# A change to a kernel

A Trainium2 kernel in raw Bass. Each change is traced through the code before it is run; then its result is given, and at the end why.

## The inputs

The reference program's inputs, by name, type and shape:

~~~text
L0_attn_x: float32 [16, 256, 128]
L0_attn_w_qkv: float32 [128, 384]
L0_attn_w_out: float32 [128, 128]
L0_attn_b_out: float32 [128]
L0_attn_proj: float32 [16, 8, 32]
L0_ffn_router_w: float32 [8, 128]
L0_ffn_router_b: float32 [8]
L0_ffn_temperature: float32 [1]
L0_ffn_wg: float32 [8, 128, 256]
L0_ffn_wp: float32 [8, 128, 256]
L0_ffn_wo: float32 [8, 256, 128]
~~~

## The kernel

This version passes the check below. Parts that the changes do not touch are left out, as marked.

~~~python
from contextlib import ExitStack
import concourse.bass as bass
from concourse import mybir
F32 = mybir.dt.float32
I32 = mybir.dt.int32
ALU = mybir.AluOpType
ACT = mybir.ActivationFunctionType
AX_X = mybir.AxisListType.X
P = 128
LN_EPS = 1e-5
DEN_EPS = 1e-6
GATE_EPS = 1e-8
SINKHORN_ITERS = 3
SQRT_TABLE = "sqrt_and_others"
EXP_LN_TABLE = "natural_log_exp_and_others"
F32R = mybir.dt.float32r
def build_program(nc, x, wqT, wkT, wv, w_out, b_out, proj, router_wT, router_b, temperature, w_expert, out):
    D = wv.shape[0]
    NT = x.shape[1] // D
    NB = NT // 2
    HEADS, F = 16, proj.shape[1]
    HD = D // HEADS
    E = router_wT.shape[1]
    FF = w_expert.shape[2] // 3
    FC = FF // P
    FEAT = HEADS * F
    CH = FEAT // P
    HC = HEADS // CH
    VC = HC * HD
    AUG = VC + HC
    TOPK = 2
    ST = 256
    SLOT_TILES = (NT * P * TOPK - E) // ST + E
    GROUP = 4
    NG = NT // GROUP
    RING = 8
    BY_ACT = 2
    ROUTED = 2
    SPLIT = ROUTED + 1
    LOWS = 2 + NB - SPLIT
    LINKS = 8
    EARLY = 8
    slots_x = nc.dram_tensor("slots_x", [SLOT_TILES * ST, D], F32, kind="Internal").ap()
    slots_y = nc.dram_tensor("slots_y", [SLOT_TILES * ST, D], F32, kind="Internal").ap()
    with ExitStack() as ctx:
        def sb(name, shape, dt=F32):
            return ctx.enter_context(nc.sbuf_tensor(name, shape, dt))
        def sem(name):
            return ctx.enter_context(nc.semaphore(name))
        ident = sb("ident", [P, P])
        ones = sb("ones", [P, P])
        earlier = sb("earlier", [P, P])
# ... lines 53 to 63 left out
        wqT_sb, wkT_sb, wv_sb, w_out_sb = (sb(n, [P, D]) for n in ("wqT_sb", "wkT_sb", "wv_sb", "w_out_sb"))
        b_out_sb = sb("b_out_sb", [P, D])
        proj_sb = sb("proj_sb", [P, F])
        proj_diag = sb("proj_diag", [P, HEADS, F])
# ... lines 68 to 70 left out
        router_b_sb = sb("router_b_sb", [P, E])
        temp_sb = sb("temp_sb", [P, 1])
        temp_lim = sb("temp_lim", [P, 1])
        inv_temp = sb("inv_temp", [P, 1])
# ... lines 75 to 91 left out
        W = NT * E
        scores = sb("scores", [P, W])
        row_max, row_sum, row_ln = (sb(n, [P, NT]) for n in ("row_max", "row_sum", "row_ln"))
        row_shift, row_exp, row_log = (sb(n, [P, W]) for n in ("row_shift", "row_exp", "row_log"))
# ... lines 96 to 109 left out
        slot_i = [sb(f"slot_i{k}", [P, NT], I32) for k in range(TOPK)]
        past = sb("past", [P, SLOT_TILES, E])
        expert_f = sb("expert_f", [P, SLOT_TILES])
        expert_i = sb("expert_i", [P, SLOT_TILES], I32)
        w_tile = [sb(f"w_tile{i}", [P, 3 * FF]) for i in range(4)]
        x_tile = [sb(f"x_tile{i}", [P, 2, D]) for i in range(2)]
        xT_tile = [sb(f"xT_tile{i}", [P, ST]) for i in range(2)]
        gate_act = [sb(f"gate_act{i}", [P, FC * ST]) for i in range(2)]
        hidden = [sb(f"hidden{i}", [P, FC, ST]) for i in range(2)]
        y_tile = [sb(f"y_tile{i}", [P, 2, D]) for i in range(2)]
        y_back = sb("y_back", [P, RING, TOPK, D])
        bank = [ctx.enter_context(nc.psum_tensor(f"bank{i}", [P, 512], F32)) for i in range(8)]
        V_BANK, Z_BANK, QT_BANK, KV_BANK, ROUTE_BANK = 0, 1, 5, 6, 7
        ND = CH * AUG
        x_landed = [sem(f"x_landed{g}") for g in range(NG)]
        weights_landed, zeros_landed = sem("weights_landed"), sem("zeros_landed")
        zeros_set, consts_set, ident_set, chunk_mask_set = (
            sem(n) for n in ("zeros_set", "consts_set", "ident_set", "chunk_mask_set"))
        stats_done, moments_done, std_done, rstd_done, shift_done = (
            sem(n) for n in ("stats_done", "moments_done", "std_done", "rstd_done", "shift_done"))
        xn_by_dve, xn_by_act, high_ready, low_ready = (
            sem(n) for n in ("xn_by_dve", "xn_by_act", "high_ready", "low_ready"))
        xnT_ready, xnT_copied, scores_ready, base_added = (
            sem(n) for n in ("xnT_ready", "xnT_copied", "scores_ready", "base_added"))
        diag_ready, w_feat_ready, w_feat_copied = sem("diag_ready"), sem("w_feat_ready"), sem("w_feat_copied")
        xT_staged = [sem(f"xT_staged{i}") for i in range(2)]
        z_ready, z_negmax, z_shifted, feat_ready = (
            sem(n) for n in ("z_ready", "z_negmax", "z_shifted", "feat_ready"))
        v_ready, v_copied, kv_ready, kv_masked = (sem(n) for n in ("v_ready", "v_copied", "kv_ready", "kv_masked"))
        qT_ready, qT_copied, nd_ready, den_step, att_ready = (
            sem(n) for n in ("qT_ready", "qT_copied", "nd_ready", "den_step", "att_ready"))
        attT_ready, attT_copied, proj_ready, acc_added = (
            sem(n) for n in ("attT_ready", "attT_copied", "proj_ready", "acc_added"))
        route_step = sem("route_step")
        row_shifted, row_exped, row_summed, row_lned, row_normed = (
            sem(n) for n in ("row_shifted", "row_exped", "row_summed", "row_lned", "row_normed"))
        cols_in, col_maxed, col_summed, col_lned, col_normed, rows_in = (
            sem(n) for n in ("cols_in", "col_maxed", "col_summed", "col_lned", "col_normed", "rows_in"))
        gates_exped, mask_ready, counts_ready, slots_ready, experts_ready = (
            sem(n) for n in ("gates_exped", "mask_ready", "counts_ready", "slots_ready", "experts_ready"))
        scattered = sem("scattered")
        w_landed = [sem(f"w_landed{i}") for i in range(4)]
        rows_landed = [sem(f"rows_landed{i}") for i in range(2)]
        y_stored = [sem(f"y_stored{i}") for i in range(2)]
        xT_ready, xT_copied, up_ready, relu_done, hidden_ready, y_ready, y_copied = (
            sem(n) for n in ("xT_ready", "xT_copied", "up_ready", "relu_done", "hidden_ready", "y_ready", "y_copied"))
        gathered = [sem(f"gathered{i}") for i in range(RING)]
        row_added = [sem(f"row{k}_added") for k in range(TOPK)]
        out_stored = sem("out_stored")
        N_WEIGHTS = 9
        def routing_tile(j):
            return (j % 2) * NB + j // 2
        def by_tile(t):
            return t[:, :].rearrange("p (i e) -> p i e", e=E)
        def wide(t, n):
            return t[:, :].unsqueeze(2).broadcast_to([P, t.shape[1], n])
        def over_tiles(t, n):
            return t[:, :].unsqueeze(1).broadcast_to([P, n, t.shape[1]])
        def late(v, n):
            return not isinstance(v, int) or v >= n
        def attend_early(engine, step):
            step(-1, -1, 1, back=False, tail=False, route=True)
            step(0, 0, 0, tail=False, route=True)
            for b in range(1, ROUTED):
                step(b, b // 2, b % 2, route=True)
            with engine.Fori(ROUTED // 2, EARLY // 2 - 1) as i:
                step(2 * i, i, 0)
                step(2 * i + 1, i, 1)
            step(EARLY - 2, EARLY // 2 - 1, 0)
            step(EARLY - 1, EARLY // 2 - 1, 1, front=False)
            step(EARLY, EARLY // 2, 0, front=False, back=False)
        def attend_late(step):
            for b in range(EARLY - 1, NB + 1):
                step(b, b // 2, b % 2, front=b + 1 < NB, back=EARLY <= b < NB, tail=b > EARLY)
        def ahead(n, q, r):
            return 4 * q + r + n, q + (r + n) // 4, (r + n) % 4
        def exists(k):
            return not isinstance(k, int) or k < SLOT_TILES
        def experts(engine, step):
            for k in range(4):
                step(k // 4, k % 4)
            last = (SLOT_TILES - 4) // 4
            with engine.Fori(1, last) as q:
                for r in range(4):
                    step(q, r)
            for k in range(4 * last, SLOT_TILES):
                step(k // 4, k % 4)
        block = ctx.enter_context(nc.Block())
        @block.sync
        def _(sp):
# ... lines 200 to 203 left out
            for dst, src in ((wv_sb[:, :], wv), (w_out_sb[:, :], w_out), (b_out_sb[:, :], b_out.broadcast_to([P, D])),
                             (router_b_sb[:, :], router_b.broadcast_to([P, E])),
                             (temp_sb[:, :], temperature.broadcast_to([P, 1]))):
                sp.dma_start(dst, src).then_inc(weights_landed, 16)
            sp.wait_ge(zeros_set, 1)
            ZR = ST * SLOT_TILES // P
            for r in range(0, ZR, 2):
                rows = slots_x.rearrange("(p r) d -> p (r d)", p=P)
                sp.dma_start(rows[:, r * D:(r + 2) * D], zeros[:, :]).then_inc(zeros_landed, 16)
            def stage(f_half, par):
                f = 2 * f_half + par
                sp.wait_ge(z_ready, 4 * (f - 1))
                sp.wait_ge(v_ready, f - 1)
                cols = bass.ds(f * (2 * P), 2 * P)
                sp.dma_start(xT_stage[par][:, :], xnT[:, cols]).then_inc(xT_staged[par], 16)
                sp.dma_start(xT_parts_stage[par][:, :, :].bitcast(F32), xnT_parts[:, :, cols].bitcast(F32))\
                    .then_inc(xT_staged[par], 16)
            sp.wait_ge(xnT_copied, NG)
            sp.wait_ge(low_ready, LOWS)
            with sp.Fori(ROUTED // 2, EARLY // 2 - 1) as i:
# ... lines 224 to 228 left out
            def load_rows(k, q, r):
                if late(k, 2):
                    sp.wait_ge(xT_ready, k - 1)
                sp.dma_start(x_tile[r % 2][:, :, :],
                             xs[bass.ds(k, 1), :, :, :].rearrange("a p t d -> (a p) t d"))\
                    .then_inc(rows_landed[r % 2], 16)
            def load_weights(k, q, r):
                sp.reg_load(expert_reg, expert_i[0:1, bass.ds(k, 1)])
                e = bass.ds(sp.snap(expert_reg, min_val=0, max_val=E - 1), 1)
                if late(k, 4):
                    sp.wait_ge(y_ready, k - 3)
                sp.dma_start(w_tile[r][:, :], w_expert[e, :, :].rearrange("a p n -> (a p) n"))\
                    .then_inc(w_landed[r], 16)
            def store_tile(k, q, r):
                sp.wait_ge(y_copied, k + 1)
                sp.dma_start(ys[bass.ds(k, 1), :, :, :].rearrange("a p t d -> (a p) t d"),
                             y_tile[r % 2][:, :, :]).then_inc(y_stored[r % 2], 16)
            def expert_step(q, r):
                weights, rows = ahead(3, q, r), ahead(4, q, r)
                if exists(weights[0]) and late(weights[0], 4):
                    load_weights(*weights)
                if exists(rows[0]):
                    load_rows(*rows)
                store_tile(*ahead(0, q, r))
# ... lines 253 to 259 left out
            for g in range(NG):
# ... lines 261 to 263 left out
                sp.dma_start(out[:, cols], acc[:, g * GROUP:(g + 1) * GROUP, :].rearrange("p j d -> p (j d)"))\
                    .then_inc(out_stored, 16)
            sp.wait_ge(out_stored, 16 * NG)
        @block.gpsimd
        def _(pool):
            pool.memset(zeros[:, :], 0.0).then_inc(zeros_set, 1)
            pool.memset(ident[:, :], 0.0).then_inc(zeros_set, 1)
            pool.memset(eps_tile[:, :], LN_EPS).then_inc(consts_set, 1)
            pool.memset(ones[:, :], 1.0).then_inc(consts_set, 1)
            pool.memset(head_of_row[:, :], 1.0).then_inc(zeros_set, 1)
            pool.memset(earlier[:, :], 1.0).then_inc(zeros_set, 1)
            pool.memset(scan_keep[:, :, :], 1.0).then_inc(zeros_set, 1)
            for i in range(2):
                pool.memset(v_aug[i][:, :, :, VC:AUG], 1.0).then_inc(consts_set, 1)
            pool.wait_ge(zeros_set, 5)
            pool.affine_select(out=ident[:, :], in_=ident[:, :], compare_op=ALU.not_equal, fill=1.0, base=0,
# ... lines 280 to 282 left out
            pool.affine_select(out=earlier[:, :], in_=earlier[:, :], compare_op=ALU.is_ge, fill=0.0, base=-1,
                               pattern=[[1, P]], channel_multiplier=-1).then_inc(consts_set, 1)
            pool.wait_ge(zeros_set, 6)
            pool.affine_select(out=head_of_row[:, :], in_=head_of_row[:, :], compare_op=ALU.is_ge, fill=0.0,
                               base=HD - 1, pattern=[[HD, HEADS]], channel_multiplier=-1).then_inc(ident_set, 1)
            pool.memset(scan_keep[:, :, 0:1], 0.0).then_inc(consts_set, 1)
            pool.iota(rank_of_expert[:, :], pattern=[[-1, E]], base=E, channel_multiplier=0,
                      allow_small_or_imprecise_dtypes=True).then_inc(consts_set, 1)
            pool.iota(tile_number[:, :, :], pattern=[[1, SLOT_TILES], [0, E]], base=0, channel_multiplier=0,
                      allow_small_or_imprecise_dtypes=True).then_inc(consts_set, 1)
            pool.wait_ge(weights_landed, 16 * N_WEIGHTS)
            for g in range(NG):
                tiles = acc[:, g * GROUP:(g + 1) * GROUP, :]
                pool.wait_ge(xn_by_dve, g + 1)
                pool.wait_ge(xn_by_act, g + 1)
                pool.tensor_tensor(tiles, tiles, xn[:, g * GROUP:(g + 1) * GROUP, :], ALU.add)\
                    .then_inc(base_added, 1)
                pool.wait_ge(base_added, 2 * g + 1)
                pool.tensor_tensor(tiles, tiles, over_tiles(b_out_sb, GROUP), ALU.add).then_inc(base_added, 1)
            for n in range(2):
                pool.wait_ge(high_ready, n + 1)
# ... lines 304 to 312 left out
            pool.wait_ge(slots_ready, TOPK)
            pool.wait_ge(zeros_landed, 16 * (ST * SLOT_TILES // P // 2))
            for j in range(NT):
                i = routing_tile(j)
                for k in range(TOPK):
                    pool.indirect_dma_start(slots_x, bass.IndirectOffsetOnAxis(slot_i[k][:, i:i + 1], 0),
                                            xn[:, j, :], None).then_inc(scattered, 16)
            pool.wait_ge(y_stored[0], 16 * ((SLOT_TILES + 1) // 2))
            pool.wait_ge(y_stored[1], 16 * (SLOT_TILES // 2))
            for j in range(NT):
                i = routing_tile(j)
                if j >= RING:
                    pool.wait_ge(row_added[1], j - RING + 1)
                for k in range(TOPK):
                    pool.indirect_dma_start(y_back[:, j % RING, k, :], None, slots_y,
                                            bass.IndirectOffsetOnAxis(slot_i[k][:, i:i + 1], 0))\
                        .then_inc(gathered[j % RING], 16)
            for r in range(RING):
                pool.wait_ge(gathered[r], 16 * TOPK * (NT // RING))
        CONSTS = 8
        @block.tensor
        def _(pe):
            pe.wait_ge(weights_landed, 16 * N_WEIGHTS)
            pe.wait_ge(diag_ready, 1)
            diag = proj_diag[:, :, :].rearrange("p h f -> p (h f)")
            pe.matmul(bank[2][:, :], wkT_sb[:, :], diag, start=True, stop=True).then_inc(w_feat_ready, 1)
            pe.matmul(bank[3][:, :], wqT_sb[:, :], diag, start=True, stop=True).then_inc(w_feat_ready, 1)
            def transposes(g):
                if g >= 2:
                    pe.wait_ge(xnT_copied, g - 1)
                pe.wait_ge(xn_by_dve, g + 1)
                pe.wait_ge(xn_by_act, g + 1)
                for t in range(GROUP):
                    mm = pe.transpose(bank[g % 2][:, t * P:(t + 1) * P], xn[:, g * GROUP + t, :], ident[:, :])
                mm.then_inc(xnT_ready, 1)
            def router(g):
                pe.wait_ge(xnT_copied, g + 1)
                for t in range(GROUP):
                    j = g * GROUP + t
                    i = routing_tile(j)
                    mm = pe.matmul(bank[ROUTE_BANK][:, i * E:(i + 1) * E], xnT[:, j * P:(j + 1) * P],
                                   router_sb[:, :], start=True, stop=True)
                mm.then_inc(scores_ready, 1)
            pe.wait_ge(ident_set, 1)
            for g in range(NG + 1):
                if g < NG:
                    transposes(g)
                if g >= 1:
                    router(g - 1)
            def xT(f, par, half):
                if isinstance(f, int):
                    return xnT[:, (2 * f + half) * P:(2 * f + half + 1) * P]
                return xT_stage[par][:, half * P:(half + 1) * P]
            def xT_part(f, par, half, part):
                if isinstance(f, int):
                    return xnT_parts[:, part, (2 * f + half) * P:(2 * f + half + 1) * P]
                return xT_parts_stage[par][:, part, half * P:(half + 1) * P]
            def z(n, f, f_half, par):
                if n == 0 and not isinstance(f, int):
                    pe.wait_ge(xT_staged[par], 32 * (f_half + par - ROUTED // 2))
                if late(f, 1):
                    pe.wait_ge(z_shifted, 4 * f + n - 3)
                if not late(f, SPLIT):
                    pe.matmul(bank[Z_BANK + n][:, :], xT(f, par, n % 2), w_feat[:, n // 2, :],
                              start=True, stop=True).then_inc(z_ready, 1)
                    return
                pe.wait_ge(low_ready, LOWS)
                for x_part, w_part in ((0, 0), (0, 1), (1, 0)):
                    mm = pe.matmul(bank[Z_BANK + n][:, :], xT_part(f, par, n % 2, x_part),
                                   w_feat_parts[:, w_part, n // 2, :],
                                   start=(x_part + w_part == 0), stop=(x_part == 1))
                mm.then_inc(z_ready, 1)
            def v(f, par):
                if late(f, 1):
                    pe.wait_ge(v_copied, f)
                for h in range(2):
                    mm = pe.matmul(bank[V_BANK][:, h * P:(h + 1) * P], xT(f, par, h),
                                   wv_sb[:, :], start=True, stop=True)
                mm.then_inc(v_ready, 1)
            def kv(b, par):
                pe.wait_ge(feat_ready, 4 * b + 2)
                pe.wait_ge(v_copied, b + 1)
                if late(b, 1):
                    pe.wait_ge(att_ready, b)
                if isinstance(b, int) and b == EARLY:
                    pe.wait_ge(y_copied, SLOT_TILES)
                for c in range(CH):
                    for h in range(2):
                        mm = pe.matmul(bank[KV_BANK][:, c * AUG:(c + 1) * AUG], feat[par][h][:, c * P:(c + 1) * P],
                                       v_aug[par][:, h, c, :], start=(h == 0), stop=(h == 1))
                mm.then_inc(kv_ready, 1)
            def qT(h, b, par):
                pe.wait_ge(feat_ready, 4 * b + 3 + h)
                if h == 1:
                    pe.wait_ge(qT_copied, 2 * b + 1)
                elif late(b, 2):
                    pe.wait_ge(acc_added, b - 1)
                for c in range(CH):
                    mm = pe.transpose(bank[QT_BANK][:, c * P:(c + 1) * P],
                                      feat[par][2 + h][:, c * P:(c + 1) * P], ident[:, :])
                mm.then_inc(qT_ready, 1)
            def numden(b, par):
                pe.wait_ge(qT_copied, 2 * b + 2)
                pe.wait_ge(kv_masked, b + 1)
                for h in range(2):
                    for c in range(CH):
                        at = ND + (h * CH + c) * AUG
                        mm = pe.matmul(bank[KV_BANK][:, at:at + AUG], qT_sb[h][:, c * P:(c + 1) * P],
                                       kv_sb[par][:, c, :], start=True, stop=True)
                mm.then_inc(nd_ready, 1)
            def attention_T(b):
                pe.wait_ge(att_ready, b + 1)
                for h in range(2):
                    mm = pe.transpose(bank[V_BANK][:, (2 + h) * P:(3 + h) * P], att[:, h * P:(h + 1) * P],
                                      ident[:, :])
                mm.then_inc(attT_ready, 1)
            def project(b, last):
                pe.wait_ge(attT_copied, b + 1)
                if not last:
                    pe.wait_ge(qT_copied, 2 * b + 4)
                for h in range(2):
                    mm = pe.matmul(bank[QT_BANK][:, h * P:(h + 1) * P], attT[:, h * P:(h + 1) * P],
                                   w_out_sb[:, :], start=True, stop=True)
                mm.then_inc(proj_ready, 1)
            def route_link(n):
                part = n % 5
                if n >= 5 * SINKHORN_ITERS:
                    if n == 5 * SINKHORN_ITERS + 1:
                        pe.wait_ge(mask_ready, 1)
                        pe.matmul(bank[ROUTE_BANK][:, 0:W], earlier[:, :], mask[:, :], start=True, stop=True)
                        pe.matmul(bank[ROUTE_BANK][:, W:2 * W], ones[:, :], mask[:, :], start=True, stop=True)\
                            .then_inc(counts_ready, 1)
                elif part == 2:
                    pe.wait_ge(row_normed, n // 5 + 1)
                    for h in range(2):
                        mm = pe.transpose(bank[ROUTE_BANK][:, h * P:(h + 1) * P], row_log[:, h * P:(h + 1) * P],
                                          ident[:, :])
                    mm.then_inc(cols_in, 1)
                elif part == 4:
                    pe.wait_ge(col_normed, n // 5 + 1)
                    for h in range(2):
                        mm = pe.transpose(bank[ROUTE_BANK][:, W + h * P:W + (h + 1) * P],
                                          col_log[:, h * P:(h + 1) * P], ident[:, :])
                    mm.then_inc(rows_in, 1)
            def step(b, b_half, par, front=True, back=True, tail=True, route=False):
                f, f_half, f_par = b + 1, b_half + par, 1 - par
                link = LINKS * f if route else None
                if front:
                    z(0, f, f_half, f_par)
                if route and link >= 1:
                    route_link(link - 1)
                if front:
                    z(1, f, f_half, f_par)
                if route:
                    for n in range(3):
                        route_link(link + n)
                    z(2, f, f_half, f_par)
                if front:
                    v(f, f_par)
                if back:
                    kv(b, par)
                if tail:
                    attention_T(b - 1)
                if back:
                    qT(0, b, par)
                if route:
                    route_link(link + 3)
                    route_link(link + 4)
                    z(3, f, f_half, f_par)
                elif front:
                    z(2, f, f_half, f_par)
                if back:
                    qT(1, b, par)
                if route:
                    route_link(link + 5)
                    route_link(link + 6)
                elif front:
                    z(3, f, f_half, f_par)
                if tail:
                    project(b - 1, last=not back)
                if back:
                    numden(b, par)
            pe.wait_ge(w_feat_copied, 2)
            attend_early(pe, step)
            def rows_T(k, q, r):
                pe.wait_ge(rows_landed[r % 2], 16 * (2 * q + r // 2 + 1))
                if late(k, 2):
                    pe.wait_ge(xT_copied, k - 1)
                for t in range(2):
                    mm = pe.transpose(bank[r % 2][:, t * P:(t + 1) * P], x_tile[r % 2][:, t, :], ident[:, :])
                mm.then_inc(xT_ready, 1)
            def up(k, q, r):
                pe.wait_ge(xT_copied, k + 1)
                pe.wait_ge(w_landed[r], 16 * (q + 1))
                if late(k, 2):
                    pe.wait_ge(hidden_ready, k - 1)
                for half in range(2):
                    for c in range(FC):
                        at = half * FF + c * P
                        mm = pe.matmul(bank[2 + 2 * half + r % 2][:, c * ST:(c + 1) * ST], w_tile[r][:, at:at + P],
                                       xT_tile[r % 2][:, :], start=True, stop=True)
                    mm.then_inc(up_ready, 1)
            def down(k, q, r):
                pe.wait_ge(hidden_ready, k + 1)
                if late(k, 2):
                    pe.wait_ge(y_copied, k - 1)
                for t in range(2):
                    for c in range(FC):
                        at = 2 * FF + c * D
                        mm = pe.matmul(bank[6 + r % 2][:, t * D:(t + 1) * D], hidden[r % 2][:, c, t * P:(t + 1) * P],
                                       w_tile[r][:, at:at + D], start=(c == 0), stop=(c == FC - 1))
                mm.then_inc(y_ready, 1)
            def expert_step(q, r):
                if exists(ahead(2, q, r)[0]):
                    rows_T(*ahead(2, q, r))
                if exists(ahead(1, q, r)[0]):
                    up(*ahead(1, q, r))
                down(*ahead(0, q, r))
            pe.wait_ge(acc_added, EARLY)
            rows_T(0, 0, 0)
            rows_T(1, 0, 1)
            up(0, 0, 0)
            experts(pe, expert_step)
            attend_late(step)
        @block.scalar
        def _(act):
            act.preload_act_table_set(SQRT_TABLE)
            for dst, src in ((router_sb[:, :], router_wT), (proj_sb[:, :], proj), (wkT_sb[:, :], wkT),
                             (wqT_sb[:, :], wqT)):
                act.dma_start(dst, src).then_inc(weights_landed, 16)
            act.wait_ge(consts_set, CONSTS)
            def root(g):
                act.wait_ge(moments_done, g + 1)
                tiles = slice(g * GROUP, (g + 1) * GROUP)
                act.activation(std[:, tiles], moments[:, tiles, 1], ACT.Sqrt, bias=eps_tile[:, :])\
                    .then_inc(std_done, 1)
            def normalise(g):
                act.wait_ge(shift_done, g + 1)
                for j in range((g + 1) * GROUP - BY_ACT, (g + 1) * GROUP):
                    ins = act.activation(xn[:, j, :], acc[:, j, :], ACT.Identity, bias=shift[:, j:j + 1],
                                         scale=rstd[:, j:j + 1])
                ins.then_inc(xn_by_act, 1)
            def copy_xnT(g):
                act.wait_ge(xnT_ready, g + 1)
                act.copy(xnT[:, g * GROUP * P:(g + 1) * GROUP * P], bank[g % 2][:, :]).then_inc(xnT_copied, 1)
            for g in range(NG + 2):
                if g < NG:
                    root(g)
                if 1 <= g <= NG:
                    normalise(g - 1)
                if g >= 2:
                    copy_xnT(g - 2)
                if g == 3:
                    for n in range(2):
                        act.wait_ge(w_feat_ready, n + 1)
                        act.copy(w_feat[:, n, :], bank[2 + n][:, :]).then_inc(w_feat_copied, 1)
            act.preload_act_table_set(EXP_LN_TABLE)
            def features(n, f, par):
                act.wait_ge(z_shifted, 4 * f + n + 1)
                if late(f, 2):
                    if n < 2:
                        act.wait_ge(kv_ready, f - 1)
                    else:
                        act.wait_ge(qT_ready, 2 * f - 4 + n - 1)
                act.activation(feat[par][n][:, :], z_sb[n][:, :], ACT.Exp).then_inc(feat_ready, 1)
            def copy_v(f, par):
                act.wait_ge(v_ready, f + 1)
                if late(f, 2):
                    act.wait_ge(kv_ready, f - 1)
                act.copy(v_aug[par][:, :, :, 0:VC], bank[V_BANK][:, 0:2 * P]
                         .rearrange("p (h c v) -> p h c v", h=2, c=CH)).then_inc(v_copied, 1)
            def copy_qT(h, b):
                act.wait_ge(qT_ready, 2 * b + h + 1)
                if late(b, 1):
                    act.wait_ge(nd_ready, b)
                act.copy(qT_sb[h][:, :], bank[QT_BANK][:, :]).then_inc(qT_copied, 1)
            def copy_attT(b):
                act.wait_ge(attT_ready, b + 1)
                if late(b, 1):
                    act.wait_ge(proj_ready, b)
                act.copy(attT[:, :], bank[V_BANK][:, 2 * P:4 * P]).then_inc(attT_copied, 1)
            def route_link(n):
                it, part = n // 5, n % 5
                if n == 5 * SINKHORN_ITERS:
                    act.wait_ge(rows_in, SINKHORN_ITERS)
                    act.activation(gate_exp[:, :], bank[ROUTE_BANK][:, W:2 * W], ACT.Exp).then_inc(gates_exped, 1)
                elif n < 5 * SINKHORN_ITERS:
                    if part == 0:
                        act.wait_ge(row_shifted, it + 1)
                        act.activation(row_exp[:, :], row_shift[:, :], ACT.Exp).then_inc(row_exped, 1)
                    elif part == 1:
                        act.wait_ge(row_summed, it + 1)
                        act.activation(row_ln[:, :], row_sum[:, :], ACT.Ln).then_inc(row_lned, 1)
                    elif part == 3:
                        act.wait_ge(col_maxed, it + 1)
                        act.activation(col_exp[:, :], bank[ROUTE_BANK][:, 0:W], ACT.Exp, bias=col_negmax[:, :],
                                       accum_out=col_sum[:, :]).then_inc(col_summed, 1)
                        act.wait_ge(col_summed, it + 1)
                        act.activation(col_ln[:, :], col_sum[:, :], ACT.Ln).then_inc(col_lned, 1)
            def step(b, b_half, par, front=True, back=True, tail=True, route=False):
                f, f_par = b + 1, 1 - par
                link = LINKS * f if route else None
                def links(*slots):
                    for n in slots:
                        if route:
                            route_link(link + n)
# ... lines 619 to 642 left out
            def copy_xT(k, q, r):
                act.wait_ge(xT_ready, k + 1)
                if late(k, 2):
                    act.wait_ge(up_ready, 2 * k - 2)
                act.copy(xT_tile[r % 2][:, :], bank[r % 2][:, 0:ST]).then_inc(xT_copied, 1)
            def relu(k, q, r):
                act.wait_ge(up_ready, 2 * k + 1)
                if late(k, 2):
                    act.wait_ge(hidden_ready, k - 1)
                act.activation(gate_act[r % 2][:, :], bank[2 + r % 2][:, :], ACT.Relu).then_inc(relu_done, 1)
            def expert_step(q, r):
                if exists(ahead(2, q, r)[0]):
                    copy_xT(*ahead(2, q, r))
                if exists(ahead(1, q, r)[0]):
                    relu(*ahead(1, q, r))
# ... lines 658 to 663 left out
        def _(dve):
# ... lines 665 to 670 left out
            def statistics(g):
                dve.wait_ge(x_landed[g], 16)
                for t in range(GROUP):
                    ins = dve.bn_stats(stats[:, g * GROUP + t, :], acc[:, g * GROUP + t, :])
                ins.then_inc(stats_done, 1)
                dve.wait_ge(stats_done, g + 1)
                for t in range(GROUP):
                    ins = dve.bn_aggr(moments[:, g * GROUP + t, :], stats[:, g * GROUP + t, :])
                ins.then_inc(moments_done, 1)
            def normalise(g):
                tiles = slice(g * GROUP, (g + 1) * GROUP)
                dve.wait_ge(std_done, g + 1)
                dve.reciprocal(rstd[:, tiles], std[:, tiles]).then_inc(rstd_done, 1)
                dve.wait_ge(rstd_done, g + 1)
                dve.scalar_tensor_tensor(shift[:, tiles], moments[:, tiles, 0], -1.0, rstd[:, tiles],
                                         ALU.mult, ALU.mult).then_inc(shift_done, 1)
                for t in range(GROUP - BY_ACT):
                    j = g * GROUP + t
                    ins = dve.tensor_scalar(xn[:, j, :], acc[:, j, :], moments[:, j, 0:1], rstd[:, j:j + 1],
                                            ALU.subtract, ALU.mult)
                ins.then_inc(xn_by_dve, 1)
            for g in range(NG + 1):
                if g < NG:
                    statistics(g)
                if g >= 1:
                    normalise(g - 1)
                if g == 1:
                    dve.wait_ge(weights_landed, 16 * N_WEIGHTS)
                    dve.wait_ge(ident_set, 2)
                    dve.tensor_tensor(proj_diag[:, :, :], over_tiles(proj_sb, HEADS), wide(head_of_row, F), ALU.mult)\
                        .then_inc(diag_ready, 1)
            def z(n, f, link=None):
                args = bank[Z_BANK + n][:, :].rearrange("p (h f) -> p h f", f=F)
                dve.wait_ge(z_ready, 4 * f + n + 1)
                dve.tensor_reduce(neg_max[n][:, :], args, AX_X, ALU.max, negate=True).then_inc(z_negmax, 1)
                if link is not None:
                    route_link(link + 2 * n)
                dve.wait_ge(z_negmax, 4 * f + n + 1)
                if late(f, 1):
                    dve.wait_ge(feat_ready, 4 * f + n - 3)
                dve.tensor_tensor(z_sb[n][:, :].rearrange("p (h f) -> p h f", f=F), args, wide(neg_max[n], F), ALU.add)\
                    .then_inc(z_shifted, 1)
                if link is not None:
                    route_link(link + 2 * n + 1)
            def mask_kv(b, par):
                dve.wait_ge(kv_ready, b + 1)
                if late(b, 2):
                    dve.wait_ge(nd_ready, b - 1)
                dve.tensor_tensor(kv_sb[par][:, :, :], bank[KV_BANK][:, 0:CH * AUG].rearrange("p (c a) -> p c a", c=CH),
                                  over_tiles(chunk_mask, CH), ALU.mult).then_inc(kv_masked, 1)
            def divide(b):
                nd = bank[KV_BANK][:, ND:ND + 2 * CH * AUG].rearrange("p (c a) -> p c a", a=AUG)
                dve.wait_ge(nd_ready, b + 1)
                dve.tensor_scalar(den[:, :, :], nd[:, :, VC:AUG], DEN_EPS, None, ALU.add).then_inc(den_step, 1)
                dve.wait_ge(den_step, 2 * b + 1)
                dve.reciprocal(inv_den[:, :, :], den[:, :, :]).then_inc(den_step, 1)
# ... lines 727 to 729 left out
                dve.tensor_tensor(att[:, :].rearrange("p (c m d) -> p c m d", c=2 * CH, m=HC),
                                  nd[:, :, 0:VC].rearrange("p c (m d) -> p c m d", m=HC),
                                  inv_den[:, :, :].unsqueeze(3).broadcast_to([P, 2 * CH, HC, HD]), ALU.mult)\
                    .then_inc(att_ready, 1)
            def add_projection(b):
                dve.wait_ge(proj_ready, b + 1)
                if not late(b, 1):
                    dve.wait_ge(base_added, 2 * NG)
                tiles = acc[:, bass.ds(2 * b, 2), :]
                dve.tensor_tensor(tiles, bank[QT_BANK][:, 0:2 * P].rearrange("p (t d) -> p t d", t=2), tiles, ALU.add)\
                    .then_inc(acc_added, 1)
            def combine(g, k):
                if k == 0:
                    dve.wait_ge(acc_added, min((g + 1) * GROUP // 2, EARLY + g - 1))
                for j in range(g * GROUP, (g + 1) * GROUP):
                    if k == 0:
                        dve.wait_ge(gathered[j % RING], 16 * TOPK * (j // RING + 1))
                    else:
                        dve.wait_ge(row_added[0], j + 1)
                    i = routing_tile(j)
                    dve.scalar_tensor_tensor(acc[:, j, :], y_back[:, j % RING, k, :], weight[k][:, i:i + 1],
                                             acc[:, j, :], ALU.mult, ALU.add).then_inc(row_added[k], 1)
            own = [0]
            def settle(ins):
                own[0] += 1
                ins.then_inc(route_step, 1)
                dve.wait_ge(route_step, own[0])
            def choose(k, values):
                settle(dve.tensor_reduce(top[k][:, :], by_tile(values), AX_X, ALU.max))
                settle(dve.tensor_tensor(by_tile(is_best), by_tile(values), wide(top[k], E), ALU.is_equal))
                settle(dve.tensor_tensor(by_tile(ranked), by_tile(is_best), over_tiles(rank_of_expert, NT), ALU.mult))
                settle(dve.tensor_reduce(best_rank[:, :], by_tile(ranked), AX_X, ALU.max))
                settle(dve.tensor_tensor(by_tile(chosen[k]), by_tile(ranked), wide(best_rank, E), ALU.is_equal))
            def route_link(n):
                it, part = n // 5, n % 5
                if n < 5 * SINKHORN_ITERS:
                    if part == 0:
                        if it == 0:
                            src = scores[:, :]
                        else:
                            dve.wait_ge(rows_in, it)
                            src = bank[ROUTE_BANK][:, W:2 * W]
                        src = src.rearrange("p (i e) -> p i e", e=E)
                        settle(dve.tensor_reduce(row_max[:, :], src, AX_X, ALU.max))
                        dve.tensor_tensor(by_tile(row_shift), src, wide(row_max, E), ALU.subtract)\
                            .then_inc(row_shifted, 1)
                    elif part == 1:
                        dve.wait_ge(row_exped, it + 1)
                        dve.tensor_reduce(row_sum[:, :], by_tile(row_exp), AX_X, ALU.add).then_inc(row_summed, 1)
                    elif part == 2:
                        dve.wait_ge(row_lned, it + 1)
                        dve.tensor_tensor(by_tile(row_log), by_tile(row_shift), wide(row_ln, E), ALU.subtract)\
                            .then_inc(row_normed, 1)
                    elif part == 3:
                        dve.wait_ge(cols_in, it + 1)
                        dve.tensor_reduce(col_negmax[:, :], bank[ROUTE_BANK][:, 0:W], AX_X, ALU.max, negate=True)\
                            .then_inc(col_maxed, 1)
                    elif part == 4:
                        dve.wait_ge(col_lned, it + 1)
                        dve.tensor_scalar(col_log[:, :], bank[ROUTE_BANK][:, 0:W], col_negmax[:, :], col_ln[:, :],
                                          ALU.add, ALU.subtract).then_inc(col_normed, 1)
                elif n == 5 * SINKHORN_ITERS:
                    dve.wait_ge(gates_exped, 1)
                    settle(dve.tensor_reduce(gate_sum[:, :], by_tile(gate_exp), AX_X, ALU.add))
                    settle(dve.tensor_scalar(gate_sum[:, :], gate_sum[:, :], GATE_EPS, None, ALU.add))
                    settle(dve.reciprocal(gate_inv[:, :], gate_sum[:, :]))
                    settle(dve.tensor_tensor(by_tile(gates), by_tile(gate_exp), wide(gate_inv, E), ALU.mult))
                    choose(0, gates)
                elif n == 5 * SINKHORN_ITERS + 1:
                    settle(dve.scalar_tensor_tensor(rest[:, :], chosen[0][:, :], -4.0, gates[:, :], ALU.mult, ALU.add))
                    choose(1, rest)
                    dve.tensor_tensor(mask[:, :], chosen[0][:, :], chosen[1][:, :], ALU.add).then_inc(mask_ready, 1)
                elif n == 5 * SINKHORN_ITERS + 2:
                    place()
                elif n == 5 * SINKHORN_ITERS + 3:
                    settle(dve.tensor_tensor(top_sum[:, :], top[0][:, :], top[1][:, :], ALU.add))
                    settle(dve.tensor_scalar(top_sum[:, :], top_sum[:, :], GATE_EPS, None, ALU.add))
                    settle(dve.reciprocal(top_inv[:, :], top_sum[:, :]))
                    for k in range(TOPK):
                        settle(dve.tensor_tensor(weight[k][:, :], top[k][:, :], top_inv[:, :], ALU.mult))
            def place():
# ... lines 811 to 827 left out
                for k in range(TOPK):
                    settle(dve.tensor_tensor(picked[k][:, :], chosen[k][:, :], position[:, :], ALU.mult))
                    settle(dve.tensor_reduce(slot_f[k][:, :], by_tile(picked[k]), AX_X, ALU.add))
                    dve.tensor_copy(slot_i[k][:, :], slot_f[k][:, :]).then_inc(slots_ready, 1)
                settle(dve.tensor_tensor(past[:, :, :], tile_number[:, :, :], over_tiles(tiles_end, SLOT_TILES), ALU.is_ge))
                settle(dve.tensor_reduce(expert_f[:, :], past[:, :, :], AX_X, ALU.add))
                dve.tensor_scalar(expert_i[:, :], expert_f[:, :], float(E - 1), None, ALU.min).then_inc(experts_ready, 1)
            def step(b, b_half, par, front=True, back=True, tail=True, route=False, group=None):
                f = b + 1
                link = LINKS * f if route else None
                if tail:
                    divide(b - 1)
                if front:
                    z(0, f, link)
                    z(1, f, link)
                if back:
                    mask_kv(b, par)
                if group is not None:
                    combine(group, 0)
                if front:
                    z(2, f, link)
                if group is not None:
                    combine(group, 1)
                if front:
                    z(3, f, link)
                if tail:
                    if group is not None:
                        dve.wait_ge(row_added[TOPK - 1], (group + 1) * GROUP)
                    add_projection(b - 1)
            def high(whole, part):
                dve.tensor_copy(part, whole).then_inc(high_ready, 1)
            for n in range(2):
                dve.wait_ge(w_feat_copied, n + 1)
                high(w_feat[:, n, :], w_feat_parts[:, 0, n, :])
            for lo, hi in ((SPLIT * 2 * P, (NG - 1) * GROUP * P), ((NG - 1) * GROUP * P, NT * P)):
                dve.wait_ge(xnT_copied, hi // (GROUP * P))
                high(xnT[:, lo:hi], xnT_parts[:, 0, lo:hi])
            dve.wait_ge(chunk_mask_set, 1 + 2 * HC)
            dve.wait_ge(consts_set, CONSTS)
            settle(dve.tensor_scalar(temp_lim[:, :], temp_sb[:, :], 0.1, None, ALU.max))
            settle(dve.reciprocal(inv_temp[:, :], temp_lim[:, :]))
            dve.wait_ge(scores_ready, NG)
            settle(dve.tensor_tensor(by_tile(scores), bank[ROUTE_BANK][:, 0:W].rearrange("p (i e) -> p i e", e=E),
                                     over_tiles(router_b_sb, NT), ALU.add))
            settle(dve.tensor_scalar(scores[:, :], scores[:, :], inv_temp[:, :], None, ALU.mult))
            attend_early(dve, step)
            def multiply(k, q, r):
                dve.wait_ge(relu_done, k + 1)
                dve.wait_ge(up_ready, 2 * k + 2)
                if late(k, 2):
                    dve.wait_ge(y_ready, k - 1)
                dve.tensor_tensor(hidden[r % 2][:, :, :].rearrange("p c s -> p (c s)"), bank[4 + r % 2][:, :],
                                  gate_act[r % 2][:, :], ALU.mult).then_inc(hidden_ready, 1)
            def copy_y(k, q, r):
                dve.wait_ge(y_ready, k + 1)
                if late(k, 2):
                    dve.wait_ge(y_stored[r % 2], 16 * (2 * q + r // 2))
                dve.tensor_copy(y_tile[r % 2][:, :, :].rearrange("p t d -> p (t d)"), bank[6 + r % 2][:, 0:2 * D])\
                    .then_inc(y_copied, 1)
            def expert_step(q, r):
                if exists(ahead(1, q, r)[0]):
                    multiply(*ahead(1, q, r))
                copy_y(*ahead(0, q, r))
            multiply(0, 0, 0)
            experts(dve, expert_step)
            def late_step(b, b_half, par, front, back, tail):
                group = b - EARLY if EARLY <= b < EARLY + NG else None
                step(b, b_half, par, front=front, back=back, tail=tail, group=group)
            attend_late(late_step)
            for g in range(NB + 1 - EARLY, NG):
                combine(g, 0)
                combine(g, 1)
def kernel(L0_attn_x, L0_attn_w_qkv, L0_attn_w_out, L0_attn_b_out, L0_attn_proj, L0_ffn_router_w, L0_ffn_router_b,
# ... lines 901 to 905 left out
    B, T, D = x.shape
    NT = B * T // P
    w_qkv = np.asarray(L0_attn_w_qkv)
    wg, wp, wo = (np.asarray(a) for a in (L0_ffn_wg, L0_ffn_wp, L0_ffn_wo))
    E, _, FF = wg.shape
# ... lines 911 to 926 left out
    args = [nc.dram_tensor(n, a.shape, mybir.dt.from_np(a.dtype), kind="ExternalInput").ap() for n, a in arrays.items()]
    out = nc.dram_tensor("out_dram", (P, NT * D), F32, kind="ExternalOutput").ap()
# ... lines 929 to 933 left out
~~~

## The check

Each version is built for the chip and then run in the instruction-level simulator with its race detector on. The run must end, and the outputs must be finite and agree with the reference within bounds. A version can fail by a data race, a semaphore race, a deadlock, NaN or inf, wrong values, a read of memory that it has not written, or a refusal by the build. The simulator fills memory that was never written with NaN and refuses most reads of bytes that still belong to an earlier tile. The race detector takes semaphore waits and drains, with what follows from them, as order. Queue order serves between TensorE's matmuls and transposes, except in the row-tile case below; on another engine it does not order a compute instruction's write after an earlier compute instruction's read, whatever the distance. It also counts as data races, when nothing orders them, two engines on one PSUM bank and 32-partition quadrant, reads included; two matmuls from different row tiles of one tiling mode into one bank and quadrant; and two Pool instructions in which different Q7 cores both read or both write the same 16 partitions, the cores being counted from each operand's start partition. A wait on an engine's compute instruction covers its earlier compute instructions. Most reads of SBUF or PSUM bytes last written under another tensor's name are refused, padding included.

## Change 1, to the kernel above

~~~diff
--- before.py
+++ after.py
@@ -122,7 +122,8 @@
         V_BANK, Z_BANK, QT_BANK, KV_BANK, ROUTE_BANK = 0, 1, 5, 6, 7
         ND = CH * AUG
         x_landed = [sem(f"x_landed{g}") for g in range(NG)]
-        weights_landed, zeros_landed = sem("weights_landed"), sem("zeros_landed")
+        feature_weights_landed, weights_landed, zeros_landed = (
+            sem(n) for n in ("feature_weights_landed", "weights_landed", "zeros_landed"))
         zeros_set, consts_set, ident_set, chunk_mask_set = (
             sem(n) for n in ("zeros_set", "consts_set", "ident_set", "chunk_mask_set"))
         stats_done, moments_done, std_done, rstd_done, shift_done = (
@@ -156,7 +157,7 @@
         gathered = [sem(f"gathered{i}") for i in range(RING)]
         row_added = [sem(f"row{k}_added") for k in range(TOPK)]
         out_stored = sem("out_stored")
-        N_WEIGHTS = 9
+        N_FEATURE_WEIGHTS, N_WEIGHTS = 4, 5
         def routing_tile(j):
             return (j % 2) * NB + j // 2
         def by_tile(t):
@@ -332,11 +333,14 @@
         CONSTS = 8
         @block.tensor
         def _(pe):
-            pe.wait_ge(weights_landed, 16 * N_WEIGHTS)
-            pe.wait_ge(diag_ready, 1)
-            diag = proj_diag[:, :, :].rearrange("p h f -> p (h f)")
-            pe.matmul(bank[2][:, :], wkT_sb[:, :], diag, start=True, stop=True).then_inc(w_feat_ready, 1)
-            pe.matmul(bank[3][:, :], wqT_sb[:, :], diag, start=True, stop=True).then_inc(w_feat_ready, 1)
+            def feature_weights():
+                pe.wait_ge(diag_ready, 1)
+                diag = proj_diag[:, :, :].rearrange("p h f -> p (h f)")
+                pe.matmul(bank[2][:, :], wkT_sb[:, :], diag, start=True, stop=True).then_inc(w_feat_ready, 1)
+                pe.matmul(bank[3][:, :], wqT_sb[:, :], diag, start=True, stop=True).then_inc(w_feat_ready, 1)
+            def keep_warm(n):
+                for _ in range(n):
+                    pe.matmul(bank[4][:, 0:P], ones[:, :], ones[:, :], start=True, stop=True)
             def transposes(g):
                 if g >= 2:
                     pe.wait_ge(xnT_copied, g - 1)
@@ -353,12 +357,17 @@
                     mm = pe.matmul(bank[ROUTE_BANK][:, i * E:(i + 1) * E], xnT[:, j * P:(j + 1) * P],
                                    router_sb[:, :], start=True, stop=True)
                 mm.then_inc(scores_ready, 1)
+            pe.wait_ge(consts_set, CONSTS)
+            keep_warm(24)
             pe.wait_ge(ident_set, 1)
-            for g in range(NG + 1):
-                if g < NG:
-                    transposes(g)
+            pe.wait_ge(feature_weights_landed, 16 * N_FEATURE_WEIGHTS)
+            for g in range(NG):
+                transposes(g)
                 if g >= 1:
                     router(g - 1)
+                    keep_warm(2)
+                if g == 1:
+                    feature_weights()
             def xT(f, par, half):
                 if isinstance(f, int):
                     return xnT[:, (2 * f + half) * P:(2 * f + half + 1) * P]
@@ -436,7 +445,9 @@
                 mm.then_inc(proj_ready, 1)
             def route_link(n):
                 part = n % 5
-                if n >= 5 * SINKHORN_ITERS:
+                if n < 0:
+                    router(NG - 1)
+                elif n >= 5 * SINKHORN_ITERS:
                     if n == 5 * SINKHORN_ITERS + 1:
                         pe.wait_ge(mask_ready, 1)
                         pe.matmul(bank[ROUTE_BANK][:, 0:W], earlier[:, :], mask[:, :], start=True, stop=True)
@@ -459,7 +470,7 @@
                 link = LINKS * f if route else None
                 if front:
                     z(0, f, f_half, f_par)
-                if route and link >= 1:
+                if route:
                     route_link(link - 1)
                 if front:
                     z(1, f, f_half, f_par)
@@ -492,6 +503,7 @@
                     project(b - 1, last=not back)
                 if back:
                     numden(b, par)
+            pe.wait_ge(xnT_copied, NG)
             pe.wait_ge(w_feat_copied, 2)
             attend_early(pe, step)
             def rows_T(k, q, r):
@@ -539,7 +551,7 @@
             act.preload_act_table_set(SQRT_TABLE)
             for dst, src in ((router_sb[:, :], router_wT), (proj_sb[:, :], proj), (wkT_sb[:, :], wkT),
                              (wqT_sb[:, :], wqT)):
-                act.dma_start(dst, src).then_inc(weights_landed, 16)
+                act.dma_start(dst, src).then_inc(feature_weights_landed, 16)
             act.wait_ge(consts_set, CONSTS)
             def root(g):
                 act.wait_ge(moments_done, g + 1)
@@ -695,7 +707,7 @@
                 if g >= 1:
                     normalise(g - 1)
                 if g == 1:
-                    dve.wait_ge(weights_landed, 16 * N_WEIGHTS)
+                    dve.wait_ge(feature_weights_landed, 16 * N_FEATURE_WEIGHTS)
                     dve.wait_ge(ident_set, 2)
                     dve.tensor_tensor(proj_diag[:, :, :], over_tiles(proj_sb, HEADS), wide(head_of_row, F), ALU.mult)\
                         .then_inc(diag_ready, 1)
@@ -765,6 +777,11 @@
                 if n < 5 * SINKHORN_ITERS:
                     if part == 0:
                         if it == 0:
+                            dve.wait_ge(scores_ready, NG)
+                            settle(dve.tensor_tensor(
+                                by_tile(scores), bank[ROUTE_BANK][:, 0:W].rearrange("p (i e) -> p i e", e=E),
+                                over_tiles(router_b_sb, NT), ALU.add))
+                            settle(dve.tensor_scalar(scores[:, :], scores[:, :], inv_temp[:, :], None, ALU.mult))
                             src = scores[:, :]
                         else:
                             dve.wait_ge(rows_in, it)
@@ -864,12 +881,9 @@
                 high(xnT[:, lo:hi], xnT_parts[:, 0, lo:hi])
             dve.wait_ge(chunk_mask_set, 1 + 2 * HC)
             dve.wait_ge(consts_set, CONSTS)
+            dve.wait_ge(weights_landed, 16 * N_WEIGHTS)
             settle(dve.tensor_scalar(temp_lim[:, :], temp_sb[:, :], 0.1, None, ALU.max))
             settle(dve.reciprocal(inv_temp[:, :], temp_lim[:, :]))
-            dve.wait_ge(scores_ready, NG)
-            settle(dve.tensor_tensor(by_tile(scores), bank[ROUTE_BANK][:, 0:W].rearrange("p (i e) -> p i e", e=E),
-                                     over_tiles(router_b_sb, NT), ALU.add))
-            settle(dve.tensor_scalar(scores[:, :], scores[:, :], inv_temp[:, :], None, ALU.mult))
             attend_early(dve, step)
             def multiply(k, q, r):
                 dve.wait_ge(relu_done, k + 1)
~~~

### Trace

1. The diff, in order.
 - `feature_weights_landed` is a new semaphore beside `weights_landed`.
 - `N_WEIGHTS` goes from 9 to 5, and `N_FEATURE_WEIGHTS` is 4.
 - PE: the opening wait goes, and the two w_feat matmuls (banks 2, 3) move into `feature_weights()`, called at g == 1.
 - PE: `keep_warm` writes bank 4, columns 0:128, from `ones`.
 - PE: the group loop is `range(NG)`, and `router(NG - 1)` moves to `route_link(-1)` (bank 7).
 - PE: an `xnT_copied >= NG` wait is added before the attention.
 - ACT: its four loads increment the new semaphore.
 - DVE: the g == 1 wait is on the new semaphore, a `weights_landed` wait comes before `temp_lim`, and the two `scores` instructions move into `route_link(0)`.

2. Semaphore sums. ACT issues router_sb, proj_sb, wkT_sb and wqT_sb, four DMAs, so `feature_weights_landed` ends at 64, and both its waits ask for 64. SP issues wv, w_out, b_out, router_b and temp, five DMAs, so `weights_landed` ends at 80. Pool and DVE wait for 80. The old total, 9, equals 4 + 5, so no further load is hidden in it. Every wait asks for the full sum, so no partial count from DMAs in flight can meet one.

3. Removed PE wait: which loads did it cover? PE reads wkT, wqT and router_sb, which `pe.wait_ge(feature_weights_landed, 16 * N_FEATURE_WEIGHTS)` covers before the loop. It also reads wv_sb in `v` and w_out_sb in `project`, and no direct PE wait on `weights_landed` is left. The question is whether `v(0)` can read wv_sb before it lands.
 The first step has b = -1, f = 0, link = 0. PE's order is z(0), route_link(-1), z(1), then route_link(0), (1), (2), then z(2), and only then `v(f, f_par)`. In route_link(2), part == 2, so `pe.wait_ge(row_normed, n // 5 + 1)` waits for 1. DVE increments `row_normed` in its own route_link(2), which follows `dve.wait_ge(weights_landed, 16 * N_WEIGHTS)` in its program. PE thus inherits the arrival of all five loads before v(0). `project` is later still. The route through `row_normed` closes it.

4. Other readers of the five. Pool keeps its own `weights_landed` wait before `b_out_sb`. DVE reads temp_sb directly after the new wait and router_b_sb later, in route_link(0). Between the old and new DVE wait positions come statistics, normalise, `high` on w_feat and xnT, and the proj_diag product. The product reads proj_sb, covered by 64, and head_of_row, covered by `ident_set` 2. None of these reads one of the five SP loads.

5. `keep_warm(24)`. `ones` is written by Pool with a `consts_set` increment. The printed increments are eps, ones, two v_aug, earlier, scan_keep and two iotas: 8, which is CONSTS. The PE wait for 8 covers `ones`, and it also covers the earlier Pool instructions, so `ident_set` 1 is already met by ident's own select. The operands are fp32 [128,128], the output is 512 bytes in one bank, and start and stop are set: legal, with one row tile.

6. Does bank 4 meet another user? It is Z_BANK + 3, so its next user is z(3), written by PE. DVE reads it after `z_ready` 4, and no keep_warm is issued after the group loop. The Trainium skill's TensorE page says matmuls start and complete in program order, so z(3)'s own start lands after every warm write. Transposes use banks 0 and 1, w_feat banks 2 and 3, and the router bank 7. Nothing reads the warm result.

7. Order of the group loop, run by hand.
 - g = 0: transposes(0) needs xn group 0.
 - g = 1: transposes(1) needs `xn_by_dve` 2 and `xn_by_act` 2; router(0) needs `xnT_copied` 1; two warm matmuls follow; then feature_weights needs `diag_ready`.
 DVE produces the diagonal at its g == 1, before normalise(1), so it waits on nothing from PE. ACT reaches copy_xnT(0) at g == 2 after normalise(1), and waits for `w_feat_ready` only at g == 3 after copy_xnT(1), which needs transposes(1), already issued.
 A middle trip, g = 3: transposes(3) needs `xnT_copied` 2, which ACT gives at g == 3 ahead of the w_feat copies. The last trip does transposes(NG-1) and router(NG-2). Is there a cycle through w_feat? PE's two matmuls come before anything that needs ACT to pass g == 3, so there is none.

8. Entry to the attention. z(0) writes bank 1, last used by a transpose and read by ACT's copy; `pe.wait_ge(xnT_copied, NG)` now precedes it and also covers xnT. z(1) and z(2) write banks 2 and 3, whose ACT reads end before `pe.wait_ge(w_feat_copied, 2)`. Bank 0 for v is covered by the same NG wait.

9. The moved router group. `route_link(link - 1)` now runs for link 0 as n = -1, which takes `if n < 0`. Other routed steps have f = 1 and 2, links 8 and 16, giving n = 7 and 15, as before. PE's sequence is z(0), then router(NG-1), whose last matmul raises `scores_ready` to NG.
 DVE's z(0) waits for `z_ready` 1, reduces into neg_max, and calls route_link(0), which waits for `scores_ready` NG. PE needs nothing from DVE between z(0) and that increment: `late(0, 1)` is false, so z(1) has no z_shifted wait either. No deadlock arises here.

10. Bank 7 between PE and DVE. DVE's add reads it after all NG groups are written. PE's next write there is the transpose in route_link(2), after `row_normed` 1. That DVE instruction is issued after the add was settled by `route_step`. ACT's bank 7 reads come after `col_maxed` or `rows_in`. So no two engines share the bank unordered.

11. The moved DVE pair. `settle` advances own[0] to 1 and 2 for temp_lim and inv_temp, then 3 and 4 for the scores, each followed by its wait; the next settle, row_max, is 5. Thus the in-place scale follows the add's completion, and the reduce reads finished scores. inv_temp was settled earlier, and the branch still sets `src = scores[:, :]` before the rearrange. The add has one PSUM input and one SBUF input, as before.

12. The body of ACT's step is partly left out. Its visible links wait for `row_shifted`, still produced in DVE's route_link(0) at the same place in z(0), and the diff leaves ACT's step alone. DVE's z_shifted for n = 0 still comes after route_link(0), so the relative order ACT sees is the same.

13. Weighing. No fault was found. The riskiest access is PE's read of wv_sb in v(0) without a direct load wait; `pe.wait_ge(row_normed, n // 5 + 1)` in route_link(2), behind DVE's `weights_landed` wait, closes it. The late router group is closed by `dve.wait_ge(scores_ready, NG)`. The forecast is a pass.

Verdict before the run: it passes the check (chance of passing: 91 in 100).

### Result

The version passed the check.

## Why change 1 passed

A near version failed with a data race:

~~~text
PsumBankConflict: PSUM bank conflict (core 0): Activation READ(bank1) and the earlier PE WRITE(bank1) both use PSUM bank 1, partitions 0-31, and nothing orders them: the earlier instruction is PE instruction #101 and engine Activation is only synchronized with PE instructions through #94.
Prior Instruction I-1076 :  PE Matmult wait:S[w_feat_copied]>=2 out=[dt.float32@bank1_set:[[512, 128], [1, 512]]] in=[dt.float32@w_feat_set:[[1024, 128], [1, 512]], dt.float32@xnT_set:[[4096, 128], [1, 128]]] start_tensor_calc=True stop_tensor_calc=True tile_size=(128, 128) tile_position=(0, 0)  update:S[z_ready]++1
[cut]
~~~

From that version to this one:

~~~diff
--- before.py
+++ after.py
@@ -504,4 +504,5 @@
                 if back:
                     numden(b, par)
+            pe.wait_ge(xnT_copied, NG)
             pe.wait_ge(w_feat_copied, 2)
             attend_early(pe, step)
~~~

Moving `router(NG - 1)` out of the group loop is the delicate edit. Its `pe.wait_ge(xnT_copied, g + 1)`, at g = NG - 1, was what kept PE's first attention matmul behind ACT's last copy. Now z(0) is issued before `route_link(link - 1)` reaches that router. The new `pe.wait_ge(xnT_copied, NG)` restores the order.

The near version lacks only that line. The xnT row of 4096 in its message gives NT = 32 and NG = 8, so transposes(7) use bank 1, which is also z(0)'s bank (Z_BANK + 0). Without the line, the strongest wait is router(6)'s `xnT_copied` 7; `w_feat_copied` 2 covers ACT only to its g == 3. So `copy_xnT(7)` may still read bank 1 while z(0) writes it.

The ids fit. PE's 24 + 14 warm matmuls, 32 transposes, 28 router matmuls and 2 feature matmuls make 100, so z(0) is #101. Four router and two warm matmuls lie between it and the last transpose, #94, which `copy_xnT` waits for.

The check states the rule, and the message applies it: two engines on one bank and quadrant need an order, reads included. The Trainium skill's PSUM page calls it a hardware error. The near version on a chip: not run.

The trace in hindsight. The forecast was right. Step 8 decided it: it named z(0) on bank 1 after ACT's copy and the line `pe.wait_ge(xnT_copied, NG)`, which is exactly what the near version lacks. Step 13 ranked the wv_sb read in v(0) as riskiest instead; that read is closed through `row_normed`, and the run reported nothing there. Step 5 relied partly on left-out lines for the `ident_set` increment of ident's select, and step 12 on ACT's partly printed step; the pass settles both for the checker.

To carry over. When a block that is moved later on one engine carried a semaphore wait, list what that wait also ordered for the instructions it used to precede, here the first attention matmul's reuse of the PSUM bank that ACT was still copying.
